# A change to a kernel

A Trainium2 kernel in Tile. Each change is traced through the code before it is run; then its result is given, and at the end why.

## The inputs

From the reference program:

~~~python
kernel_name = 'mk_perceiver_d1_seqx_r2_31ae89'
~~~

The reference program's inputs, by name, type and shape:

~~~text
x: float32 [16, 128, 512]
ctx_1024: float32 [16, 2048, 512]
L0_attn_Wq_down: float32 [512, 1024]
L0_attn_Wk_down: float32 [512, 1024]
L0_attn_Wv_down: float32 [512, 1024]
L0_attn_Wq_up_c: float32 [64, 16]
L0_attn_Wq_up_e: float32 [64, 16]
L0_attn_Wk_up_c: float32 [64, 16]
L0_attn_Wk_up_e: float32 [64, 16]
L0_attn_Wv_up: float32 [64, 32]
L0_attn_Wc: float32 [512, 512]
L0_ffn_Wr: float32 [8, 512]
L0_ffn_A: float32 [8, 64, 512]
L0_ffn_Bw: float32 [8, 512, 64]
~~~

## The kernel

This version passes the check below.

~~~python
import math
from contextlib import ExitStack
import numpy as np
import concourse.bass as bass
import concourse.tile as tile
from concourse import bacc, mybir
from concourse._compat import with_exitstack
from concourse.bass_utils import run_bass_kernel_spmd
F32 = mybir.dt.float32
I32 = mybir.dt.int32
U32 = mybir.dt.uint32
AF = mybir.ActivationFunctionType
ALU = mybir.AluOpType
AX = mybir.AxisListType
PSUM = bass.MemoryType.PSUM
P = 128
B, S, V, D = 16, 128, 2048, 512
H, L, DH = 16, 64, 32
DE = DH // 2
Q = P // 32
E, R = 8, 64
KC = D // P
VC = V // 512
HC = H // 4
TOP = 2
EPS = 1e-5
SCALE = 1.0 / math.sqrt(DH)
NEG = -1e30
C_ID, C_MASK, C_COS, C_SIN = 0, 128, 256, 384
C_ONE, C_TWO, C_ONER, C_TWOR, C_RANK, C_P = 514, 515, 516, 517, 518, 519
C_N = 520
PARTNERS = [i ^ 1 for i in range(DH)]
def constants():
    c = np.zeros((P, C_N), np.float32)
    c[:, C_ID : C_ID + P] = np.eye(P)
    c[:, C_MASK : C_MASK + P] = np.where(np.tril(np.ones((S, S), bool)), 0.0, NEG)
    inv = (1.0 / np.float32(10000.0) ** (np.arange(0, DE, 2, dtype=np.float32) / DE)).astype(np.float32)
    freqs = np.arange(S, dtype=np.float32)[:, None] * inv[None, :]
    emb = np.concatenate((freqs, freqs), axis=-1)
    cos, sin = np.ones((DH, S), np.float32), np.zeros((DH, S), np.float32)
    cos[DE:] = np.cos(emb).T
    sin[DE:] = np.sin(emb).T * np.tile(np.array([-1.0, 1.0], np.float32), DE // 2)[:, None]
    c[:, C_COS : C_COS + S] = np.tile(cos, (4, 1))
    c[:, C_SIN : C_SIN + S] = np.tile(sin, (4, 1))
    at = np.arange(P)
    c[:, C_ONE], c[:, C_TWO] = at < R, at >= R
    c[:, C_ONER], c[:, C_TWOR] = R * (at < R), R * (at >= R)
    c[:, C_RANK], c[:, C_P] = at % R, at
    return c
@with_exitstack
def perceiver_block(ctx: ExitStack, tc: tile.TileContext, io: dict, out: bass.AP):
    nc = tc.nc
    const = ctx.enter_context(tc.tile_pool(name="const", bufs=1))
    p1 = ctx.enter_context(tc.tile_pool(name="p1", bufs=1))
    p2 = ctx.enter_context(tc.tile_pool(name="p2", bufs=2))
    p3 = ctx.enter_context(tc.tile_pool(name="p3", bufs=3))
    p4 = ctx.enter_context(tc.tile_pool(name="p4", bufs=4))
    ps_sc = ctx.enter_context(tc.tile_pool(name="ps_sc", bufs=2, space=PSUM))
    ps_av = ctx.enter_context(tc.tile_pool(name="ps_av", bufs=2, space=PSUM))
    ps_acc = ctx.enter_context(tc.tile_pool(name="ps_acc", bufs=4, space=PSUM))
    dram = ctx.enter_context(tc.tile_pool(name="dram", bufs=2, space=bass.MemoryType.DRAM))
    cst = const.tile([P, C_N], F32, name="cst")
    nc.scalar.dma_start(cst[:, : C_MASK], io["consts"][:, : C_MASK])
    nc.gpsimd.dma_start(cst[:, C_MASK :], io["consts"][:, C_MASK :])
    ident = cst[:, C_ID : C_ID + P]
    ones = const.tile([P, P], F32, name="ones")
    nc.gpsimd.memset(ones, 1.0)
    mhalf = const.tile([P, 1], F32, name="mhalf")
    nc.gpsimd.memset(mhalf, -0.5)
    pT = const.tile([P, Q, H, 32], F32, name="pT")
    nc.gpsimd.memset(pT, 0.0)
    class InOrder:
        def __init__(self, engine):
            self.engine = engine
        def __getattr__(self, name):
            issue = getattr(self.engine, name)
            return lambda *args, **kwargs: tc.keep_in_program_order(issue(*args, **kwargs))
    pe, dve, act, pool, sp = map(InOrder, (nc.tensor, nc.vector, nc.scalar, nc.gpsimd, nc.sync))
    matmul, transpose, load = pe.matmul, pe.transpose, sp.dma_start
    def bank(of, tag, name):
        return of.tile([P, 512], F32, tag=tag, name=name)
    def column(at):
        return cst[:, at : at + 1]
    def early(b):
        return b < 2
    def late(b):
        return b >= B - 2
    class Norm:
        def __init__(self, src, name, n=P, tag="h", mixed=False, hT=None, by_act=False):
            self.src, self.name, self.n, self.tag, self.mixed, self.hT = src, name, n, tag, mixed, hT
            self.by_act = by_act
        def moments(self, later=False):
            n = self.n
            stats = p2.tile([P, 6], F32, tag="stats", name=f"st_{self.name}")[:n]
            dve.bn_stats(stats, self.src)
            self.mv = p2.tile([P, 2], F32, tag="mv", name=f"mv_{self.name}")[:n]
            dve.bn_aggr(self.mv, stats)
            return self if later else self.root()
        def root(self):
            n = self.n
            self.rstd = p2.tile([P, 1], F32, tag="rstd", name=f"rs_{self.name}")[:n]
            pool.tensor_scalar_add(self.rstd, self.mv[:, 1:2], EPS)
            pool.tensor_tensor(self.rstd, self.rstd, mhalf[:n], ALU.pow)
            if self.by_act:
                self.shift = p2.tile([P, 1], F32, tag="shift", name=f"sh_{self.name}")
                pool.tensor_scalar(
                    self.shift, self.mv[:, 0:1], self.rstd, -1.0, ALU.mult, ALU.mult
                )
            return self
        def rows(self):
            of = p2 if self.tag == "h" else p1
            self.h = of.tile([P, D], F32, tag=self.tag, name=f"{self.tag}_{self.name}")[: self.n]
            to, of = self.h, self.src
            if self.by_act:
                act.activation(to, of, AF.Identity, bias=self.shift, scale=self.rstd)
                return self
            if self.mixed:
                to = to.rearrange("p (c a j) -> p c a j", c=KC, j=Q)
                of = of.rearrange("p (c j a) -> p c a j", c=KC, j=Q)
            dve.tensor_scalar(to, of, self.mv[:, 0:1], self.rstd, ALU.subtract, ALU.mult)
            return self
        def turned(self):
            of, tag = self.hT
            self.hT = of.tile([P, Q, KC, 32], F32, tag=tag, name=f"{tag}_{self.name}")
            if self.mixed:
                tr = bank(ps_acc, "acc", f"tr_{self.name}")
                for c in range(KC):
                    transpose(tr[:, c * P : (c + 1) * P], self.h[:, c * P : (c + 1) * P], ident)
                act.copy(
                    self.hT.rearrange("p i c b -> p c i b"),
                    tr.rearrange("p (c i b) -> p c i b", c=KC, i=Q),
                )
                return self.hT
            t = p2.tile([P, Q, KC, 32], F32, tag="turn", name=f"turn_{self.name}")
            dve.transpose(
                t.rearrange("p j c b -> p c j b"),
                self.h.rearrange("p (c j a) -> p c j a", c=KC, j=Q),
            )
            d = dram.tile([P, Q, P], F32, tag="turn", name=f"d_{self.name}")
            sp.dma_start(d, t.rearrange("p j c b -> p j (c b)"))
            sp.dma_start(
                self.hT.rearrange("p i c b -> p i (c b)"),
                d.rearrange("(i a) j f -> (a j) i f", i=Q),
            )
            return self.hT
    w, down = {}, {}
    up = const.tile([P, 3, DH], F32, name="up")
    def load_weight(n, tag="ctxT"):
        down[n] = []
        for g in range(2):
            t = p4.tile([P, 4, D], F32, tag=tag, name=f"down_{n}_{g}")
            load(
                t, io[f"W{n}_downT"][g * 512 : (g + 1) * 512].rearrange("(a p) c -> p a c", p=P)
            )
            down[n].append(t)
    def fold_products(i, n, g):
        banks = [bank(ps_acc, "acc", f"fold_{n}_{g}_{j}") for j in range(2)]
        for a in range(4):
            for j, ps in enumerate(banks):
                rows = slice(j * L, (j + 1) * L)
                matmul(
                    ps[a * DH : (a + 1) * DH, :], up[rows, i, :], down[n][g][rows, a, :],
                    start=True, stop=True,
                )
        folded = []
        for j, ps in enumerate(banks):
            t = p2.tile([P, D], F32, tag=("h", "turn")[j], name=f"folded_{n}_{g}_{j}")
            (dve.tensor_copy if j else act.copy)(t, ps)
            folded.append(t)
        return folded
    def fold_turned(n, g, folded):
        if n not in w:
            w[n] = const.tile([P, KC, D], F32, name=f"w_{n}")
        by_head = w[n].rearrange("p c (g a j e) -> p c g a j e", g=2, a=4, j=2)
        for j, t in enumerate(folded):
            tr = bank(ps_sc, "sc", f"tr_fold_{n}_{g}_{j}")
            for c in range(KC):
                transpose(tr[:, c * P : (c + 1) * P], t[:, c * P : (c + 1) * P], ident)
            (dve.tensor_copy if j else act.copy)(
                by_head[:, :, g, :, j, :], tr.rearrange("p (c a e) -> p c a e", c=KC, a=4)
            )
    xs, turned_cts, cts = {}, {}, {}
    def load_x(b):
        if b < B:
            xs[b] = p3.tile([P, D], F32, tag="x", name=f"x_{b}")
            load(xs[b], io["x"][b])
    def load_turned(b, v):
        if b < B:
            t = p4.tile([P, KC, 512], F32, tag="ctxT", name=f"ctxT_{b}_{v}")
            load(t, io["ctxT"][b, v])
            turned_cts[b, v] = t
    def load_ctx(b, v):
        if b < B:
            t = p4.tile([P, 4, D], F32, tag="ctx", name=f"ctx_{b}_{v}")
            load(
                t, io["ctx"][b, v * 512 : (v + 1) * 512].rearrange("(p j) d -> p j d", j=4)
            )
            cts[b, v] = t
    norms, hTs = {}, {}
    mores, halves_of, state = {}, {}, {}
    scs, mxs, psc, parts, dens, rdens, avs, spreads, trs = ({} for _ in range(9))
    x1s, x2s, projected, partners, turned_qk, values, hTvs = ({} for _ in range(7))
    atts, ys, yTs, os_, routes, mids, ffns = ({} for _ in range(7))
    def norm1(b):
        norms[1, b] = Norm(xs[b], f"1_{b}", mixed=early(b), hT=(p2, "hT1"), by_act=b > 2).moments()
    def turn(n, b):
        hTs[n, b] = norms[n, b].turned()
    def score(b, v, js=range(4)):
        ct, hT = turned_cts[b, v], hTs[1, b]
        if 0 in js:
            psc[b, v] = bank(ps_sc, "sc", f"psc_{b}_{v}").rearrange("p (j t) -> p j t", j=4)
        ps = psc[b, v]
        for j in js:
            for c in range(KC):
                matmul(
                    ps[:, j, :], ct[:, c, j * P : (j + 1) * P], hT[:, :, c, :],
                    start=(c == 0), stop=(c == KC - 1),
                )
    def keep_score(b, v):
        if v == 0:
            scs[b] = p1.tile([P, VC, 4, S], F32, tag="blocks" if b == 1 else "sc", name=f"sc_{b}")
            mxs[b] = p1.tile([P, 4, S], F32, tag="mx", name=f"mx_{b}")
        sc, mx, ps = scs[b], mxs[b], psc.pop((b, v))
        act.copy(sc[:, v], ps)
        if 0 < v < VC - 1:
            dve.tensor_tensor(mx, ps, mx if v > 1 else sc[:, 0], ALU.max)
        if v == VC - 1:
            most = p1.tile([P, S], F32, tag="most", name=f"most_{b}")
            for to, in0, in1 in (
                (mx[:, 2:], ps[:, 2:], mx[:, 2:]), (ps[:, :2], ps[:, :2], mx[:, :2]),
                (mx[:, 3], ps[:, 1], mx[:, 3]), (ps[:, 0], ps[:, 0], mx[:, 2]), (most, ps[:, 0], mx[:, 3]),
            ):
                dve.tensor_tensor(to, in0, in1, ALU.max)
            mxs[b] = most
    def scored(b, v):
        score(b, v)
        keep_score(b, v)
    def turn_max(b):
        trs[b] = bank(ps_acc, "acc", f"tr_m_{b}")
        transpose(trs[b][:, :S], mxs.pop(b), ident)
    def most(b):
        nm = p2.tile([P, 1], F32, tag="nm", name=f"nm_{b}")
        dve.tensor_reduce(nm, trs.pop(b)[:, :S], AX.X, ALU.max, negate=True)
        trs[b] = nm
    def spread(b):
        spreads[b] = bank(ps_acc, "acc", f"spread_{b}")
        transpose(spreads[b][:, :S], trs.pop(b).to_broadcast([P, P]), ident)
    def less(b, v):
        sc = scs[b]
        dve.tensor_tensor(
            sc[:, v], sc[:, v], spreads[b][:, None, :S].to_broadcast([P, 4, S]), ALU.add
        )
    def power(b, v):
        act.activation(scs[b][:, v], scs[b][:, v], AF.Exp)
    def sums(b, by=dve):
        sc = scs[b]
        part = p1.tile([P, S], F32, tag="part", name=f"part_{b}")
        parts[b] = part
        if by_halves(b):
            of = halves_of[b]
            dve.tensor_reduce(
                part.rearrange("p (m t) -> p m t", m=2),
                of[:, :2].rearrange("p m v k t -> p m t (v k)"), AX.X, ALU.add,
            )
            return
        t = p1.tile([P, 4, S], F32, tag="first", name=f"sums_{b}")
        for v in range(1, VC):
            by.tensor_tensor(t, sc[:, v], t if v > 1 else sc[:, 0], ALU.add)
        by.tensor_tensor(t[:, :2], t[:, :2], t[:, 2:], ALU.add)
        by.tensor_tensor(part, t[:, 0], t[:, 1], ALU.add)
    HT, HD = S // 2, D // 2
    def by_halves(b):
        return 1 < b < B - 1
    def context_halves(b, v, by=pool):
        if not by_halves(b):
            return
        ct = cts[b, v]
        b11, b12, b21, b22 = (ct[:, 2 * k : 2 * k + 2, n * HD : (n + 1) * HD] for k in (0, 1) for n in (0, 1))
        more = p4.tile([P, 3, 2, HD], F32, tag="more", name=f"more_{b}_{v}")
        by.tensor_tensor(more[:, 1], b22, b12, ALU.subtract)
        by.tensor_tensor(b12, b12, b11, ALU.subtract)
        by.tensor_tensor(more[:, 0], b22, b12, ALU.subtract)
        by.tensor_tensor(more[:, 2], b21, more[:, 0], ALU.subtract)
        mores[b, v] = more
    def token_halves(b):
        sc = scs[b]
        a11, a12, a21, a22 = (
            sc[:, :, 2 * k : 2 * k + 2, m * HT : (m + 1) * HT] for m in (0, 1) for k in (0, 1)
        )
        t = p1.tile([P, 4, VC, 2, HT], F32, tag="blocks", name=f"blocks_{b}")
        pool.tensor_tensor(t[:, 0], a11, a12, ALU.add)
        dve.tensor_tensor(t[:, 1], a21, a22, ALU.add)
        dve.tensor_tensor(a21, a11, a21, ALU.subtract)
        dve.tensor_tensor(t[:, 2], t[:, 1], a11, ALU.subtract)
        pool.tensor_tensor(t[:, 3], t[:, 0], t[:, 1], ALU.subtract)
        halves_of[b] = t
    def attend_halves(b, v, parts=(0, 1)):
        sc, ct, more, t = scs[b], cts[b, v], mores[b, v], halves_of.get(b)
        if (v, parts[0]) == (0, 0):
            avs[b] = [bank(ps_av, "av", f"av_{b}_{i}") for i in range(2)]
        one, two = avs[b]
        low, high = slice(0, HT), slice(HT, S)
        left, right = slice(0, HD), slice(HD, D)
        of_k = []
        if 0 in parts:
            of_k = [(
                (low, left, one, sc[:, v, k, low], ct[:, k, left]),
                (high, left, two, sc[:, v, 2 + k, high], more[:, 2, k]),
            ) for k in range(2)]
        if 1 in parts:
            of_k += [(
                (low, left, two, sc[:, v, 2 + k, low], ct[:, 2 + k, left]),
                (high, left, one, t[:, 2, v, k], more[:, 0, k]),
                (low, right, two, t[:, 3, v, k], ct[:, 2 + k, right]),
                (high, right, two, t[:, 1, v, k], ct[:, k, right]),
            ) for k in range(2)]
        for k, products in enumerate(of_k):
            for at, cols, ps, tokens, features in products:
                matmul(
                    ps[at, cols], tokens, features,
                    start=(v == 0 and k % 2 == 0 and cols == left),
                    stop=(v == VC - 1 and k % 2 == 1 and cols == right),
                )
        if 1 in parts:
            for k, at in enumerate((low, high)):
                matmul(
                    one[at, right], sc[:, v, k, high], more[:, 1, k], start=False, stop=(v == VC - 1)
                )
    def attended(b):
        if not by_halves(b):
            return
        one, _ = avs[b]
        first = p1.tile([P, 2, HD], F32, tag="first", name=f"first_{b}")
        moved = p1.tile([P, 2, HD], F32, tag="moved", name=f"moved_{b}")
        act.copy(moved[HT:], one[:HT].rearrange("p (n d) -> p n d", n=2))
        act.copy(first[:HT, 0], one[:HT, :HD])
        state[b] = first, moved
    def halves_of_product(b):
        return (ps.rearrange("p (n d) -> p n d", n=2) for ps in avs[b])
    def begin_join(b):
        if not by_halves(b):
            return
        (one, two), (first, moved) = halves_of_product(b), state[b]
        dve.tensor_tensor(moved[HT:], one[HT:], moved[HT:], ALU.add)
        dve.tensor_tensor(two[HT:], two[HT:], moved[HT:, :1].to_broadcast([HT, 2, HD]), ALU.add)
        act.copy(first[:HT, 1], two[HT:, 1])
    def joined(b):
        if not by_halves(b):
            return
        (one, two), (first, moved) = halves_of_product(b), state.pop(b)
        dve.tensor_tensor(two[HT:], two[HT:], moved[HT:, 1:].to_broadcast([HT, 2, HD]), ALU.add)
        dve.tensor_tensor(two[:HT], two[:HT], first[:HT], ALU.add)
    def attend(b, v, parts=(0, 1)):
        if by_halves(b):
            return attend_halves(b, v, parts)
        if parts == (0,):
            return
        sc, ct = scs[b], cts[b, v]
        if v == 0:
            avs[b] = bank(ps_av, "av", f"av_{b}")
        for j in range(4):
            matmul(
                avs[b], sc[:, v, j, :], ct[:, j, :],
                start=(v == 0 and j == 0), stop=(v == VC - 1 and j == 3),
            )
    def whole(b):
        dens[b] = bank(ps_acc, "acc", f"den_{b}")
        transpose(dens[b][:, :P], parts.pop(b), ident)
    def portion(b):
        rdens[b] = p2.tile([P, 1], F32, tag="rden", name=f"rden_{b}")
        dve.tensor_reduce(rdens[b], dens.pop(b)[:, :P], AX.X, ALU.add)
        dve.reciprocal(rdens[b], rdens[b])
    def x1_of(b):
        of = avs.pop(b)
        if by_halves(b):
            of = of[1]
        x1s[b] = p2.tile([P, D], F32, tag="x1", name=f"x1_{b}")
        dve.scalar_tensor_tensor(x1s[b], of, rdens.pop(b), xs.pop(b), ALU.mult, ALU.add)
        norms[2, b] = Norm(x1s[b], f"2_{b}", mixed=b in (0, B - 1), hT=(p1, "hT2"), by_act=0 < b < B - 1).moments()
    def project(b, n, ms=range(HC)):
        hT = hTs[2, b]
        if 0 in ms:
            projected[n, b] = bank(ps_acc, "acc", f"{n}_{b}")
        ps = projected[n, b]
        for m in ms:
            for c in range(KC):
                matmul(
                    ps[:, m * P : (m + 1) * P], w[n][:, c, m * P : (m + 1) * P], hT[:, :, c, :],
                    start=(c == 0), stop=(c == KC - 1),
                )
    def rotate(b, n, by=pool):
        ps = projected.pop((n, b))
        partner = p1.tile([P, HC, S], F32, tag=f"{n}P", name=f"{n}P_{b}")
        dve.stream_shuffle(partner.rearrange("p c t -> p (c t)"), ps, PARTNERS)
        ps = ps.rearrange("p (c t) -> p c t", c=HC)
        dve.tensor_tensor(
            ps, ps, cst[:, None, C_COS : C_COS + S].to_broadcast([P, HC, S]), ALU.mult
        )
        by.tensor_tensor(
            partner, partner, cst[:, None, C_SIN : C_SIN + S].to_broadcast([P, HC, S]), ALU.mult
        )
        partners[n, b] = ps, partner
    def rotated(b, n):
        ps, partner = partners.pop((n, b))
        turned_qk[n, b] = p1.tile([P, HC, S], F32, tag=f"{n}T", name=f"{n}T_{b}")
        dve.tensor_tensor(turned_qk[n, b], ps, partner, ALU.add)
    def order_tokens(b, copy=pool.tensor_copy):
        hTvs[b] = p1.tile([P, KC, S], F32, tag="hTv", name=f"hTv_{b}")
        copy(
            hTvs[b].rearrange("p c (i b) -> p c i b", i=Q),
            hTs[2, b].rearrange("p i c b -> p c i b"),
        )
    def project_v(b):
        hT = hTvs.pop(b)
        ps = bank(ps_acc, "acc", f"v_{b}")
        for c in range(KC):
            matmul(ps, hT[:, c, :], w["v"][:, c, :], start=(c == 0), stop=(c == KC - 1))
        projected["v", b] = ps
    def keep_v(b):
        values[b] = p1.tile([P, D], F32, tag="vv", name=f"vv_{b}")
        act.copy(values[b], projected.pop(("v", b)))
    def compare(b):
        qT, kT = turned_qk.pop(("q", b)), turned_qk.pop(("k", b))
        pss = [
            bank(*((ps_sc, "sc") if j < 2 else (ps_acc, "acc")), f"pss_{b}_{j}") for j in range(4)
        ]
        for c in range(HC):
            for j, ps in enumerate(pss):
                of = slice(j * DH, (j + 1) * DH)
                matmul(
                    ps[:, c * S : (c + 1) * S], qT[of, c, :], kT[of, c, :], start=True, stop=True
                )
        atts[b] = (
            p1.tile([P, H, S], F32, tag="att", name=f"att_{b}"),
            p2.tile([P, H], F32, tag="nmx", name=f"nmx_{b}"),
            p2.tile([P, H], F32, tag="sm", name=f"sm_{b}"),
            p2.tile([P, H], F32, tag="rsm", name=f"rsm_{b}"),
            pss,
        )
    def powers(b, g):
        att, nmx, sm, rsm, pss = atts[b]
        hs = slice(4 * g, 4 * g + 4)
        dve.scalar_tensor_tensor(
            att[:, hs, :],
            pss[g].rearrange("p (h t) -> p h t", h=4), SCALE,
            cst[:, None, C_MASK : C_MASK + S].to_broadcast([P, 4, S]),
            ALU.mult, ALU.add,
        )
        dve.tensor_reduce(nmx[:, hs], att[:, hs, :], AX.X, ALU.max, negate=True)
        for i in range(hs.start, hs.stop):
            act.activation(
                att[:, i, :], att[:, i, :], AF.Exp,
                bias=nmx[:, i : i + 1], accum_out=sm[:, i : i + 1],
            )
    def divided(b, g, by=pool):
        att, nmx, sm, rsm, pss = atts[b]
        hs = slice(4 * g, 4 * g + 4)
        dve.reciprocal(rsm[:, hs], sm[:, hs])
        if by is act:
            for i in range(hs.start, hs.stop):
                act.activation(att[:, i, :], att[:, i, :], AF.Copy, scale=rsm[:, i : i + 1])
            return
        by.tensor_tensor(
            att[:, hs, :], att[:, hs, :], rsm[:, hs, None].to_broadcast([P, 4, S]), ALU.mult
        )
    def turn_probs(b, i):
        att = atts[b][0]
        for j in range(i + 1):
            dve.transpose(
                pT[j * 32 : (j + 1) * 32, i], att[i * 32 : (i + 1) * 32, :, j * 32 : (j + 1) * 32]
            )
    def turn_heads(b, g):
        att = atts[b][0]
        tr = bank(ps_acc, "acc", f"tr_p_{b}_{g}")
        for k in range(4):
            transpose(tr[:, k * P : (k + 1) * P], att[:, 4 * g + k, :], ident)
        act.copy(
            pT[:, :, 4 * g : 4 * g + 4, :].rearrange("p i h b -> p h i b"),
            tr.rearrange("p (h i b) -> p h i b", h=4, i=Q),
        )
    def heads(b):
        vv = values[b]
        ys[b] = bank(ps_acc, "acc", f"y_{b}")
        for c in range(HC):
            for j in range(4):
                at, n = c * P + j * DH, 4 * j + c
                matmul(
                    ys[b][j * DH : (j + 1) * DH, c * P : (c + 1) * P],
                    vv[:, at : at + DH], pT[:, :, n, :], start=True, stop=True,
                )
    def keep_heads(b):
        yTs[b] = p1.tile([P, HC, S], F32, tag="yT", name=f"yT_{b}")
        act.copy(yTs[b], ys.pop(b).rearrange("p (c t) -> p c t", c=HC))
    def join(b, cs=range(HC)):
        yT = yTs[b]
        if 0 in cs:
            os_[b] = bank(ps_acc, "acc", f"o_{b}")
        for c in cs:
            matmul(os_[b], yT[:, c, :], w["c"][:, c, :], start=(c == 0), stop=(c == HC - 1))
    def x2_of(b, later=False):
        x2s[b] = p2.tile([P, D], F32, tag="x2", name=f"x2_{b}")
        dve.tensor_tensor(x2s[b], os_.pop(b), x1s[b], ALU.add)
        norms[3, b] = Norm(x2s[b], f"3_{b}", mixed=late(b), hT=(p2, "hT3"), by_act=b < B - 2).moments(later)
    def rows(n, b):
        norms[n, b].rows()
    def residual(b):
        x2, h = x2s[b], norms[3, b].h
        if late(b):
            x2 = x2.rearrange("p (c j a) -> p c a j", c=KC, j=Q)
            h = h.rearrange("p (c a j) -> p c a j", c=KC, j=Q)
        pool.tensor_tensor(x2, x2, h, ALU.add)
    def small(b, n, tag, dtype=F32):
        return p2.tile([P, n], dtype, tag=f"g_{tag}", name=f"g_{tag}_{b}")
    parts_of, logits, chosen = {}, {}, {}
    def shares(b, first=None):
        share, part = small(b, E * KC, "share"), small(b, E, "part")
        share = share.rearrange("p (e c) -> p e c", e=E)
        if first is None:
            first = hTs[3, b][:, 0, :, 0]
        (dve if late(b) else pool).tensor_tensor(
            share, w["r"].rearrange("p c e -> p e c"),
            first[:, None, :].to_broadcast([P, E, KC]), ALU.mult,
        )
        dve.tensor_reduce(part, share, AX.X, ALU.add)
        parts_of[b] = part
    def logit(b):
        logits[b] = bank(ps_acc, "acc", f"lg_{b}")
        matmul(logits[b][:, :E], ones, parts_of.pop(b), start=True, stop=True)
    def choose(b):
        z, top, best = small(b, E, "z"), small(b, 8, "top"), small(b, 8, "best", U32)
        dve.tensor_copy(z, logits.pop(b)[:, :E])
        dve.max(top, z)
        dve.max_index(best, top, z)
        at, row, picked = small(b, TOP, "at"), small(b, 1, "row"), small(b, 1, "rows", I32)
        blocks = small(b, TOP, "blocks", I32)
        dve.tensor_copy(at, best[:, :TOP])
        by = dve if late(b) else pool
        by.tensor_scalar(blocks, at, float(P), column(C_P), ALU.mult, ALU.add)
        by.tensor_scalar(row, at[:, 1:2], column(C_TWOR), column(C_RANK), ALU.mult, ALU.add)
        by.tensor_scalar(picked, at[:, 0:1], column(C_ONER), row, ALU.mult, ALU.add)
        nm, ex = small(b, 1, "nm"), small(b, 1, "ex")
        dve.tensor_scalar_mul(nm, top[:, 0:1], -1.0)
        act.activation(ex, top[:, 1:2], AF.Exp, bias=nm)
        chosen[b] = blocks, picked, ex
    def fetch(b):
        blocks, picked, ex = chosen[b]
        spare = b == B - 1
        each = p1.tile(
            [P, TOP, KC * R], F32, tag="blocks" if spare else "each", name=f"each_{b}"
        )
        for i in range(TOP):
            pool.indirect_dma_start(
                each[:, i, :], None, io["A"],
                bass.IndirectOffsetOnAxis(ap=blocks[:, i : i + 1], axis=0),
            )
        wb = p1.tile([P, D], F32, tag="first" if spare else "wb", name=f"wb_{b}")
        pool.indirect_dma_start(
            wb, None, io["BT"], bass.IndirectOffsetOnAxis(ap=picked, axis=0)
        )
        routes[b] = each, wb
    def gate(b):
        blocks, picked, ex = chosen.pop(b)
        dn, gate = small(b, 1, "dn"), small(b, 1, "gate")
        dve.tensor_scalar_add(dn, ex, 1.0)
        dve.reciprocal(dn, dn)
        dve.tensor_scalar(gate, ex, column(C_TWO), column(C_ONE), ALU.mult, ALU.add)
        dve.tensor_scalar(gate, gate, dn, None, ALU.mult)
        chosen[b] = gate
    def column_of(row, name):
        tr = bank(ps_acc, "acc", f"tr_{name}")
        for c in range(KC):
            matmul(tr[:, c : c + 1], row[:, c * P : (c + 1) * P], ones[:1, :1], start=True, stop=True)
        return tr[:, :KC]
    def first_value(b):
        column = column_of(values[b][:1, :], f"v0_{b}")
        v0 = small(b, KC, "v0")
        dve.tensor_copy(v0, column)
        state["v0"] = v0
    def first_joined(b):
        acc, v0 = bank(ps_acc, "acc", f"o0_{b}"), state["v0"]
        for c in range(KC):
            matmul(acc[:1, :], v0[:, c : c + 1], w["c"][:, c, :], start=(c == 0), stop=(c == KC - 1))
        row = p1.tile([1, D], F32, tag="moved", name=f"row_{b}")
        dve.tensor_tensor(row, acc[:1, :], x1s[b][:1, :], ALU.add)
        state["h"] = Norm(row, f"row_{b}", 1, "mx", mixed=True).moments()
    def first_turned(b):
        state["h"].rows()
    def first_shares(b):
        shares(b, column_of(state["h"].h, f"row_{b}"))
    paired = {}
    def pair(b):
        paired[b] = p1.tile([P, KC, TOP, R], F32, tag="moved", name=f"paired_{b}")
        act.copy(paired[b].rearrange("p c i r -> p i c r"), routes[b][0].rearrange("p i (c r) -> p i c r", c=KC))
    def middle(b):
        each, wb = routes[b]
        ps = bank(ps_acc, "acc", f"mid_{b}")
        for c in range(KC):
            if b in paired:
                matmul(
                    ps[:, :S], paired[b][:, c].rearrange("p i r -> p (i r)"), hTs[3, b][:, :, c, :],
                    start=(c == 0), stop=(c == KC - 1),
                )
                continue
            for i in range(TOP):
                matmul(
                    ps[i * R : (i + 1) * R, :S], each[:, i, c * R : (c + 1) * R],
                    hTs[3, b][:, :, c, :], start=(c == 0), stop=(c == KC - 1),
                )
        mids[b] = p2.tile([P, S], F32, tag="mid", name=f"mid_{b}")
        act.activation(mids[b], ps[:, :S], AF.Copy, scale=chosen.pop(b))
    def widen(b, cols=slice(0, D)):
        ffns[b] = bank(ps_acc, "acc", f"ffn_{b}_{cols.start}")
        matmul(ffns[b][:, cols], mids[b], routes[b][1][:, cols], start=True, stop=True)
    def end(b, cols=slice(0, D)):
        res = x2s[b]
        dve.tensor_tensor(res[:, cols], ffns[b][:, cols], res[:, cols], ALU.add)
        (sp if late(b) else pool).dma_start(out[b][:, cols], res[:, cols])
    def opened(b):
        norm1(b)
        rows(1, b)
        turn(1, b)
    def softened(b):
        turn_max(b)
        most(b)
    def shifted(b):
        spread(b)
        for v in range(VC):
            less(b, v)
            power(b, v)
        sums(b)
    load_x(0)
    load_turned(0, 0)
    load_x(1)
    for v in range(1, VC):
        load_turned(0, v)
    load_turned(1, 0)
    load_ctx(0, 0)
    load_turned(1, 1)
    load_turned(1, 2)
    load_ctx(0, 1)
    load_turned(1, 3)
    load_ctx(0, 2)
    load_ctx(0, 3)
    load(up, io["up"])
    norm1(0)
    warm = bank(ps_acc, "acc", "warm")
    for i in range(8):
        matmul(warm[:, :P], ones, ones, start=True, stop=True)
    rows(1, 0)
    turn(1, 0)
    score(0, 0)
    norm1(1)
    rows(1, 1)
    keep_score(0, 0)
    scored(0, 1)
    turn(1, 1)
    scored(0, 2)
    scored(0, 3)
    scored(1, 0)
    softened(0)
    scored(1, 1)
    shifted(0)
    scored(1, 2)
    scored(1, 3)
    load_weight("q")
    load_weight("k")
    attend(0, 0)
    attend(0, 1)
    softened(1)
    load_weight("v", "ctx")
    attend(0, 2)
    whole(0)
    portion(0)
    spread(1)
    for v in range(VC):
        less(1, v)
        power(1, v)
    attend(0, 3)
    load_x(2)
    load_x(3)
    for v in (0, 1):
        load_ctx(1, v)
    for v in (0, 1):
        load_turned(2, v)
    for v in (2, 3):
        load_ctx(1, v)
    for v in (2, 3):
        load_turned(2, v)
    w["c"] = const.tile([P, KC, D], F32, name="w_c")
    load(w["c"], io["Wc"].rearrange("(c p) n -> p c n", p=P))
    w["r"] = const.tile([P, KC, E], F32, name="w_r")
    load(w["r"], io["WrT"].rearrange("(c p) n -> p c n", p=P))
    halves = [(i, n, g) for i, n in enumerate(("q", "k", "v")) for g in range(2)]
    ready = None
    for at, (i, n, g) in enumerate(halves):
        folded = fold_products(i, n, g)
        if ready:
            fold_turned(*ready)
        ready = (n, g, folded)
        if at == 0:
            x1_of(0)
        if at == 1:
            rows(2, 0)
        if at == 3:
            turn(2, 0)
            order_tokens(0)
    fold_turned(*ready)
    sums(1)
    norm1(2)
    rows(1, 2)
    turn(1, 2)
    for b in range(B - 2):
        l, a, s = b - 1, b + 1, b + 2
        if b:
            turn_max(a)
            most(a)
            x2_of(l)
        project(b, "q", [0, 1])
        if b:
            spread(a)
            for v in range(VC):
                less(a, v)
                power(a, v)
            load_x(s + 1)
            load_turned(s, 3)
        order_tokens(b, act.copy)
        if b:
            rows(3, l)
        project(b, "q", [2, 3])
        rotate(b, "q")
        project(b, "k")
        rotate(b, "k")
        if b:
            turn(3, l)
        project_v(b)
        keep_v(b)
        rotated(b, "q")
        rotated(b, "k")
        attend(a, 0, (0,))
        compare(b)
        attend(a, 1, (0,))
        if by_halves(a):
            token_halves(a)
        powers(b, 0)
        attend(a, 0, (1,))
        powers(b, 1)
        if b:
            shares(l)
        context_halves(a, 3)
        powers(b, 2)
        divided(b, 0)
        attend(a, 1, (1,))
        powers(b, 3)
        if b:
            logit(l)
        divided(b, 1)
        load_ctx(a + 1, 0)
        load_ctx(a + 1, 1)
        attend(a, 2)
        load_ctx(a + 1, 2)
        divided(b, 2)
        if b:
            sums(a)
        divided(b, 3, act)
        if b:
            choose(l)
            fetch(l)
            residual(l)
        if s + 1 < B:
            norm1(s + 1)
        attend(a, 3)
        load_ctx(a + 1, 3)
        whole(a)
        attended(a)
        turn_probs(b, 0)
        begin_join(a)
        if b:
            gate(l)
        turn_probs(b, 1)
        joined(a)
        portion(a)
        x1_of(a)
        score(s, 0)
        load_turned(s + 1, 0)
        keep_score(s, 0)
        turn_probs(b, 2)
        if b:
            pair(l)
        rows(2, a)
        score(s, 1)
        load_turned(s + 1, 1)
        keep_score(s, 1)
        turn(2, a)
        turn_probs(b, 3)
        if s + 1 < B:
            rows(1, s + 1)
            turn(1, s + 1)
        context_halves(a + 1, 0)
        context_halves(a + 1, 1)
        score(s, 2)
        load_turned(s + 1, 2)
        if b:
            middle(l)
        keep_score(s, 2)
        score(s, 3)
        heads(b)
        if b:
            widen(l)
            end(l)
        keep_heads(b)
        context_halves(a + 1, 2)
        keep_score(s, 3)
        join(b)
    y, z = B - 2, B - 1
    l = y - 1
    turn_max(z)
    most(z)
    x2_of(l)
    project(y, "q", [0])
    rows(3, l)
    spread(z)
    for v in range(VC):
        less(z, v)
        power(z, v)
    project(y, "q", [1, 2, 3])
    order_tokens(y)
    turn(3, l)
    residual(l)
    rotate(y, "q")
    project(y, "k")
    rotated(y, "q")
    rotate(y, "k")
    attend(z, 0)
    rotated(y, "k")
    attend(z, 1)
    compare(y)
    sums(z, pool)
    powers(y, 0)
    powers(y, 1)
    attend(z, 2)
    powers(y, 2)
    whole(z)
    powers(y, 3)
    portion(z)
    divided(y, 0)
    attend(z, 3)
    x1_of(z)
    project_v(y)
    keep_v(y)
    shares(l)
    logit(l)
    divided(y, 1)
    rows(2, z)
    turn(2, z)
    order_tokens(z)
    choose(l)
    fetch(l)
    turn_heads(y, 0)
    turn_heads(y, 1)
    divided(y, 2, dve)
    divided(y, 3, dve)
    project(z, "q")
    rotate(z, "q", dve)
    rotated(z, "q")
    gate(l)
    turn_heads(y, 2)
    turn_heads(y, 3)
    project(z, "k")
    rotate(z, "k", dve)
    rotated(z, "k")
    heads(y)
    keep_heads(y)
    project_v(z)
    keep_v(z)
    compare(z)
    powers(z, 0)
    first_value(z)
    powers(z, 1)
    powers(z, 2)
    divided(z, 0)
    powers(z, 3)
    first_joined(z)
    middle(l)
    join(y)
    first_turned(z)
    divided(z, 1)
    turn_heads(z, 0)
    first_shares(z)
    divided(z, 2, dve)
    logit(z)
    choose(z)
    fetch(z)
    turn_heads(z, 1)
    turn_heads(z, 2)
    divided(z, 3, dve)
    x2_of(y)
    turn_heads(z, 3)
    widen(l)
    end(l)
    heads(z)
    keep_heads(z)
    rows(3, y)
    turn(3, y)
    shares(y)
    join(z, [0, 1])
    logit(y)
    join(z, [2, 3])
    choose(y)
    fetch(y)
    gate(z)
    gate(y)
    x2_of(z)
    residual(y)
    rows(3, z)
    middle(y)
    widen(y)
    turn(3, z)
    residual(z)
    end(y)
    middle(z)
    for at in (0, D // 2):
        widen(z, slice(at, at + D // 2))
        end(z, slice(at, at + D // 2))
def up_weights(p):
    up = [np.concatenate((p[f"W{n}_up_c"], p[f"W{n}_up_e"]), axis=1) for n in ("q", "k")]
    up = np.stack(up + [p["Wv_up"]], axis=1)
    return np.concatenate((up, up))
def kernel(**inputs):
    def laid(a):
        return np.ascontiguousarray(a)
    p = {k.removeprefix("L0_attn_").removeprefix("L0_ffn_"): np.asarray(v) for k, v in inputs.items()}
    mixed = np.arange(P).reshape(Q, 32).T.reshape(P)
    order = (np.arange(KC)[:, None] * P + mixed).reshape(D)
    arrays = {
        "x": laid(p["x"]),
        "ctx": laid(p["ctx_1024"]),
        "ctxT": laid(
            p["ctx_1024"][:, :, order].reshape(B, VC, P, 4, KC, P).transpose(0, 1, 5, 4, 3, 2)
        ).reshape(B, VC, P, KC, 512),
        "Wq_downT": laid(p["Wq_down"].T[:, order]),
        "Wk_downT": laid(p["Wk_down"].T[:, order]),
        "Wv_downT": laid(p["Wv_down"].T[:, order]),
        "up": laid(up_weights(p)),
        "Wc": laid(p["Wc"]),
        "WrT": laid(p["Wr"].T[order]),
        "A": laid(p["A"][:, :, order].reshape(E, R, KC, P).transpose(0, 3, 2, 1)).reshape(E * P, KC * R),
        "BT": laid(p["Bw"].transpose(0, 2, 1).reshape(E * R, D)),
        "consts": constants(),
    }
    nc = bacc.Bacc("TRN2", target_bir_lowering=False, num_devices=1, dynamic_dma_scratch_size=8192)
    io = {
        n: nc.dram_tensor(f"in_{n}_dram", a.shape, F32, kind="ExternalInput").ap()
        for n, a in arrays.items()
    }
    out = nc.dram_tensor("out_0_dram", (B, S, D), F32, kind="ExternalOutput").ap()
    with tile.TileContext(nc) as tc:
        perceiver_block(tc, io, out)
    r = run_bass_kernel_spmd(nc, [{f"in_{n}_dram": a for n, a in arrays.items()}], core_ids=[0])
    return r.results[0]["out_0_dram"]
~~~

## The check

Each version is built for the chip and then run in the instruction-level simulator with its race detector on. The run must end, and the outputs must be finite and agree with the reference within bounds. A version can fail by a data race, a semaphore race, a deadlock, NaN or inf, wrong values, a read of memory that it has not written, or a refusal by the build. The simulator fills memory that was never written with NaN and refuses most reads of bytes that still belong to an earlier tile. Tile gives a tile its slot at its first write; tiles of one tag take their slots in the order in which the code first writes them, while other ready work may be reordered; a deadlock over slots is found when the kernel is built. The race detector takes semaphore waits and drains, with what follows from them, as order. Queue order serves between TensorE's matmuls and transposes, except in the row-tile case below; on another engine it does not order a compute instruction's write after an earlier compute instruction's read, whatever the distance. It also counts as data races, when nothing orders them, two engines on one PSUM bank and 32-partition quadrant, reads included; two matmuls from different row tiles of one tiling mode into one bank and quadrant; and two Pool instructions in which different Q7 cores both read or both write the same 16 partitions, the cores being counted from each operand's start partition. A wait on an engine's compute instruction covers its earlier compute instructions. Most reads of SBUF or PSUM bytes last written under another tensor's name are refused, padding included.

## Change 1, to the kernel above

~~~diff
--- before.py
+++ after.py
@@ -417,7 +417,8 @@
             matmul(ps, hT[:, c, :], w["v"][:, c, :], start=(c == 0), stop=(c == KC - 1))
         projected["v", b] = ps
     def keep_v(b):
-        values[b] = p1.tile([P, D], F32, tag="vv", name=f"vv_{b}")
+        of, tag = (p2, "hT1") if b == B - 1 else (p1, "vv")
+        values[b] = of.tile([P, D], F32, tag=tag, name=f"vv_{b}")
         act.copy(values[b], projected.pop(("v", b)))
     def compare(b):
         qT, kT = turned_qk.pop(("q", b)), turned_qk.pop(("k", b))
@@ -431,7 +432,7 @@
                     ps[:, c * S : (c + 1) * S], qT[of, c, :], kT[of, c, :], start=True, stop=True
                 )
         atts[b] = (
-            p1.tile([P, H, S], F32, tag="att", name=f"att_{b}"),
+            p1.tile([P, H, S], F32, tag="sc" if b == B - 1 else "att", name=f"att_{b}"),
             p2.tile([P, H], F32, tag="nmx", name=f"nmx_{b}"),
             p2.tile([P, H], F32, tag="sm", name=f"sm_{b}"),
             p2.tile([P, H], F32, tag="rsm", name=f"rsm_{b}"),
@@ -469,18 +470,19 @@
             dve.transpose(
                 pT[j * 32 : (j + 1) * 32, i], att[i * 32 : (i + 1) * 32, :, j * 32 : (j + 1) * 32]
             )
-    def turn_heads(b, g):
+    ACC, AV, SC = (ps_acc, "acc"), (ps_av, "av"), (ps_sc, "sc")
+    def turn_heads(b, g, of=ACC, copy=act.copy):
         att = atts[b][0]
-        tr = bank(ps_acc, "acc", f"tr_p_{b}_{g}")
+        tr = bank(*of, f"tr_p_{b}_{g}")
         for k in range(4):
             transpose(tr[:, k * P : (k + 1) * P], att[:, 4 * g + k, :], ident)
-        act.copy(
+        copy(
             pT[:, :, 4 * g : 4 * g + 4, :].rearrange("p i h b -> p h i b"),
             tr.rearrange("p (h i b) -> p h i b", h=4, i=Q),
         )
-    def heads(b):
+    def heads(b, of=ACC):
         vv = values[b]
-        ys[b] = bank(ps_acc, "acc", f"y_{b}")
+        ys[b] = bank(*of, f"y_{b}")
         for c in range(HC):
             for j in range(4):
                 at, n = c * P + j * DH, 4 * j + c
@@ -498,17 +500,17 @@
         for c in cs:
             matmul(os_[b], yT[:, c, :], w["c"][:, c, :], start=(c == 0), stop=(c == HC - 1))
     def x2_of(b, later=False):
-        x2s[b] = p2.tile([P, D], F32, tag="x2", name=f"x2_{b}")
+        x2s[b] = (p3 if b == B - 1 else p2).tile([P, D], F32, tag="x" if b == B - 1 else "x2", name=f"x2_{b}")
         dve.tensor_tensor(x2s[b], os_.pop(b), x1s[b], ALU.add)
         norms[3, b] = Norm(x2s[b], f"3_{b}", mixed=late(b), hT=(p2, "hT3"), by_act=b < B - 2).moments(later)
     def rows(n, b):
         norms[n, b].rows()
-    def residual(b):
+    def residual(b, by=pool):
         x2, h = x2s[b], norms[3, b].h
         if late(b):
             x2 = x2.rearrange("p (c j a) -> p c a j", c=KC, j=Q)
             h = h.rearrange("p (c a j) -> p c a j", c=KC, j=Q)
-        pool.tensor_tensor(x2, x2, h, ALU.add)
+        by.tensor_tensor(x2, x2, h, ALU.add)
     def small(b, n, tag, dtype=F32):
         return p2.tile([P, n], dtype, tag=f"g_{tag}", name=f"g_{tag}_{b}")
     parts_of, logits, chosen = {}, {}, {}
@@ -531,35 +533,40 @@
         dve.tensor_copy(z, logits.pop(b)[:, :E])
         dve.max(top, z)
         dve.max_index(best, top, z)
-        at, row, picked = small(b, TOP, "at"), small(b, 1, "row"), small(b, 1, "rows", I32)
-        blocks = small(b, TOP, "blocks", I32)
+        at, blocks = small(b, TOP, "at"), small(b, TOP, "blocks", I32)
         dve.tensor_copy(at, best[:, :TOP])
-        by = dve if late(b) else pool
-        by.tensor_scalar(blocks, at, float(P), column(C_P), ALU.mult, ALU.add)
-        by.tensor_scalar(row, at[:, 1:2], column(C_TWOR), column(C_RANK), ALU.mult, ALU.add)
-        by.tensor_scalar(picked, at[:, 0:1], column(C_ONER), row, ALU.mult, ALU.add)
-        nm, ex = small(b, 1, "nm"), small(b, 1, "ex")
-        dve.tensor_scalar_mul(nm, top[:, 0:1], -1.0)
-        act.activation(ex, top[:, 1:2], AF.Exp, bias=nm)
-        chosen[b] = blocks, picked, ex
+        (dve if late(b) else pool).tensor_scalar(blocks, at, float(P), column(C_P), ALU.mult, ALU.add)
+        ex = small(b, 1, "ex")
+        act.activation(ex, top[:, 0:1], AF.Exp, bias=top[:, 1:2], scale=-1.0)
+        chosen[b] = at, blocks, ex
+    def pick(b):
+        at = chosen[b][0]
+        row, picks[b] = small(b, 1, "row"), small(b, 1, "rows", I32)
+        pool.tensor_scalar(row, at[:, 1:2], column(C_TWOR), column(C_RANK), ALU.mult, ALU.add)
+        pool.tensor_scalar(picks[b], at[:, 0:1], column(C_ONER), row, ALU.mult, ALU.add)
     def fetch(b):
-        blocks, picked, ex = chosen[b]
-        spare = b == B - 1
+        fetch_in(b)
+        pick(b)
+        fetch_out(b)
+    def fetch_in(b):
         each = p1.tile(
-            [P, TOP, KC * R], F32, tag="blocks" if spare else "each", name=f"each_{b}"
+            [P, TOP, KC * R], F32, tag="blocks" if b == B - 1 else "each", name=f"each_{b}"
         )
         for i in range(TOP):
             pool.indirect_dma_start(
                 each[:, i, :], None, io["A"],
-                bass.IndirectOffsetOnAxis(ap=blocks[:, i : i + 1], axis=0),
+                bass.IndirectOffsetOnAxis(ap=chosen[b][1][:, i : i + 1], axis=0),
             )
-        wb = p1.tile([P, D], F32, tag="first" if spare else "wb", name=f"wb_{b}")
+        routes[b] = [each]
+    def fetch_out(b):
+        wb = p1.tile([P, D], F32, tag="first" if b == B - 1 else "wb", name=f"wb_{b}")
         pool.indirect_dma_start(
-            wb, None, io["BT"], bass.IndirectOffsetOnAxis(ap=picked, axis=0)
-        )
-        routes[b] = each, wb
+            wb, None, io["BT"], bass.IndirectOffsetOnAxis(ap=picks.pop(b), axis=0)
+        )
+        routes[b].append(wb)
+    picks = {}
     def gate(b):
-        blocks, picked, ex = chosen.pop(b)
+        at, blocks, ex = chosen.pop(b)
         dn, gate = small(b, 1, "dn"), small(b, 1, "gate")
         dve.tensor_scalar_add(dn, ex, 1.0)
         dve.reciprocal(dn, dn)
@@ -582,7 +589,7 @@
             matmul(acc[:1, :], v0[:, c : c + 1], w["c"][:, c, :], start=(c == 0), stop=(c == KC - 1))
         row = p1.tile([1, D], F32, tag="moved", name=f"row_{b}")
         dve.tensor_tensor(row, acc[:1, :], x1s[b][:1, :], ALU.add)
-        state["h"] = Norm(row, f"row_{b}", 1, "mx", mixed=True).moments()
+        state["h"] = Norm(row, f"row_{b}", 1, "mx", mixed=True).moments(later=True)
     def first_turned(b):
         state["h"].rows()
     def first_shares(b):
@@ -609,11 +616,11 @@
         mids[b] = p2.tile([P, S], F32, tag="mid", name=f"mid_{b}")
         act.activation(mids[b], ps[:, :S], AF.Copy, scale=chosen.pop(b))
     def widen(b, cols=slice(0, D)):
-        ffns[b] = bank(ps_acc, "acc", f"ffn_{b}_{cols.start}")
-        matmul(ffns[b][:, cols], mids[b], routes[b][1][:, cols], start=True, stop=True)
+        ffns[b, cols.start] = bank(ps_acc, "acc", f"ffn_{b}_{cols.start}")
+        matmul(ffns[b, cols.start][:, cols], mids[b], routes[b][1][:, cols], start=True, stop=True)
     def end(b, cols=slice(0, D)):
         res = x2s[b]
-        dve.tensor_tensor(res[:, cols], ffns[b][:, cols], res[:, cols], ALU.add)
+        dve.tensor_tensor(res[:, cols], ffns[b, cols.start][:, cols], res[:, cols], ALU.add)
         (sp if late(b) else pool).dma_start(out[b][:, cols], res[:, cols])
     def opened(b):
         norm1(b)
@@ -773,9 +780,9 @@
         whole(a)
         attended(a)
         turn_probs(b, 0)
+        if b:
+            gate(l)
         begin_join(a)
-        if b:
-            gate(l)
         turn_probs(b, 1)
         joined(a)
         portion(a)
@@ -824,103 +831,110 @@
         power(z, v)
     project(y, "q", [1, 2, 3])
     order_tokens(y)
+    rotate(y, "q")
     turn(3, l)
-    residual(l)
-    rotate(y, "q")
     project(y, "k")
     rotated(y, "q")
     rotate(y, "k")
     attend(z, 0)
     rotated(y, "k")
+    compare(y)
+    powers(y, 0)
     attend(z, 1)
-    compare(y)
+    powers(y, 1)
+    residual(l)
+    shares(l)
     sums(z, pool)
-    powers(y, 0)
-    powers(y, 1)
+    powers(y, 2)
     attend(z, 2)
-    powers(y, 2)
+    logit(l)
+    powers(y, 3)
+    divided(y, 0)
+    choose(l)
+    divided(y, 1)
     whole(z)
-    powers(y, 3)
+    fetch(l)
+    attend(z, 3)
     portion(z)
-    divided(y, 0)
-    attend(z, 3)
     x1_of(z)
     project_v(y)
     keep_v(y)
-    shares(l)
-    logit(l)
-    divided(y, 1)
     rows(2, z)
     turn(2, z)
     order_tokens(z)
-    choose(l)
-    fetch(l)
+    gate(l)
+    divided(y, 2, dve)
+    divided(y, 3, dve)
     turn_heads(y, 0)
     turn_heads(y, 1)
-    divided(y, 2, dve)
-    divided(y, 3, dve)
     project(z, "q")
-    rotate(z, "q", dve)
+    rotate(z, "q")
+    turn_heads(y, 2, AV, dve.tensor_copy)
+    project(z, "k")
     rotated(z, "q")
-    gate(l)
-    turn_heads(y, 2)
-    turn_heads(y, 3)
-    project(z, "k")
-    rotate(z, "k", dve)
+    rotate(z, "k")
+    project_v(z)
+    keep_v(z)
     rotated(z, "k")
+    compare(z)
+    turn_heads(y, 3, AV)
+    powers(z, 0)
+    first_value(z)
     heads(y)
     keep_heads(y)
-    project_v(z)
-    keep_v(z)
-    compare(z)
-    powers(z, 0)
-    first_value(z)
     powers(z, 1)
     powers(z, 2)
     divided(z, 0)
     powers(z, 3)
+    divided(z, 1)
     first_joined(z)
+    join(y)
+    divided(z, 2)
+    state["h"].root()
+    turn_heads(z, 0, AV)
+    turn_heads(z, 1, AV)
+    divided(z, 3, dve)
+    x2_of(y)
+    turn_heads(z, 2, AV)
+    turn_heads(z, 3, AV)
+    first_turned(z)
     middle(l)
-    join(y)
-    first_turned(z)
-    divided(z, 1)
-    turn_heads(z, 0)
+    heads(z)
+    keep_heads(z)
     first_shares(z)
-    divided(z, 2, dve)
+    rows(3, y)
+    join(z, [0])
     logit(z)
     choose(z)
-    fetch(z)
-    turn_heads(z, 1)
-    turn_heads(z, 2)
-    divided(z, 3, dve)
-    x2_of(y)
-    turn_heads(z, 3)
+    turn(3, y)
+    fetch_in(z)
+    pick(z)
+    join(z, [1, 2])
+    shares(y)
+    logit(y)
+    join(z, [3])
+    choose(y)
+    fetch_in(y)
+    x2_of(z)
     widen(l)
-    end(l)
-    heads(z)
-    keep_heads(z)
-    rows(3, y)
-    turn(3, y)
-    shares(y)
-    join(z, [0, 1])
-    logit(y)
-    join(z, [2, 3])
-    choose(y)
-    fetch(y)
+    rows(3, z)
+    turn(3, z)
+    fetch_out(z)
+    pick(y)
+    fetch_out(y)
     gate(z)
     gate(y)
-    x2_of(z)
-    residual(y)
-    rows(3, z)
+    residual(z, dve)
+    residual(y, dve)
+    middle(z)
     middle(y)
-    widen(y)
-    turn(3, z)
-    residual(z)
-    end(y)
-    middle(z)
+    end(l)
     for at in (0, D // 2):
         widen(z, slice(at, at + D // 2))
+    widen(y)
+    for at in (0, D // 2):
         end(z, slice(at, at + D // 2))
+    end(y)
 def up_weights(p):
     up = [np.concatenate((p[f"W{n}_up_c"], p[f"W{n}_up_e"]), axis=1) for n in ("q", "k")]
     up = np.stack(up + [p["Wv_up"]], axis=1)
~~~

### Trace

1. Hunks in order.
- `keep_v`: `vv_15` moves to p2 tag `hT1`. `compare`: `att_15` moves to p1 tag `sc`.
- `turn_heads` and `heads` take a PSUM pool, and `turn_heads` a copy engine.
- `x2_of`: `x2_15` moves to p3 tag `x`. `residual` gets an engine.
- `choose`: no `nm`; the exp takes `bias=top[:, 1:2], scale=-1.0`. `pick`, `fetch_in` and `fetch_out` are split out; `routes[b]` becomes a list.
- `first_joined` defers `root()`. `ffns` is keyed by column start.
- Loop: `gate(l)` goes before `begin_join(a)`. Tail (y=14, z=15, l=13): a large reorder.

2. `vv_15`. Shape [P,512] fp32 is 2 KiB, and hT1 is [P,4,4,32], also 2 KiB, with two slots. The last hT1 tiles are `hT1_14` and `hT1_15`; `hT1_14` is read last in `score(14, 3)`, in trip b=12. `keep_v(z)` is far behind that. The old `vv` slot then keeps `vv_14`, which is now needed: `heads(y)` comes after `keep_v(z)`. With one `vv` slot that order would have tied ACT's write to a later PE read; the new tag removes the tie.

3. `att_15` in `sc`: H*S = 2048 floats, VC*4*S = 2048 floats, one slot. The last readers of `sc_15` are `attend(z, 0..3)` and `sums(z, pool)`. The first write of `att_15` is in `powers(z, 0)`, after `attend(z, 3)`. `att_14` is live until `turn_heads(y, 3, AV)`, which the text places after `compare(z)` but before `powers(z, 0)`; separate tags make this independent.

4. `x2_15` in `x`: three slots, `x_13`, `x_14`, `x_15`. `x_13` was consumed by `x1_of(13)` in trip b=12. The move is needed because `x2_13` is now read by `end(l)` after `x2_of(z)`; p2 `x2` holds only `x2_13` and `x2_14`. No third tile of that tag is requested after them.

5. `choose`: the old value was exp(top1 − top0); the new one is exp(−1·top0 + top1), the same. ScalarE computes `func(scale * in + bias)` with a per-partition pointer bias, as the Trainium skill (ScalarE: Activation LUTs) states. `top` is fp32 in SBUF, written by `dve.max`. Legal.

6. Is every name set before it is used? `pick` reads `chosen[b][0]` and so must precede `gate`, which pops the triple. Loop: `fetch(l)`, then `gate(l)`. Tail: `pick(z)`, `fetch_in(y)`, `pick(y)`, then `gate(z)`, `gate(y)`. `middle` unpacks `each, wb = routes[b]`, so it needs `fetch_out` first: `fetch_out(z)` and `fetch_out(y)` both precede `middle(z)`. `picks = {}` is bound before any call. `ACC` is bound before `def turn_heads` takes it as a default. `widen` and `end` agree on `cols.start` (0 and 256).

7. Small p2 tags, two slots, in the order 13, 15, 14. `at_14` needs `at_13` free: `pick(l)` is long past. `gate_14` needs `gate_13`: read in `middle(l)`, earlier. `mid_14` needs `mid_13`: read in `widen(l)`, earlier. `g_rows`: `rows_14` at `pick(y)` needs `rows_13`, read by `fetch(l)`. `g_ex`: `ex_13` is read in `gate(l)`, before `choose(z)`.

8. Gather buffers, one slot each. `each_14` needs `middle(l)` finished; `fetch_in(y)` is later in the text. `wb_14` needs `widen(l)`; `fetch_out(y)` is later. `each_15` is in `blocks`, whose last user `blocks_14` ended with trip b=13. `wb_15` is in `first`, last used by `sums(z, pool)`. So the Pool queue (`fetch_in(z)`, `pick(z)`, `fetch_in(y)`, `fetch_out(z)`, `pick(y)`, `fetch_out(y)`) waits only on instructions earlier in the text.

9. Norm tiles. `stats` and `mv` order: 2_z, row, 3_y, 3_z. `mv_3_y` needs `mv_2_z`, read in `rows(2, z)`. `mv_3_z` needs `mv_row`, read in `first_turned(z)`, which comes before `x2_of(z)`. `rstd_row` is written by `state["h"].root()` ahead of `x2_of(y)` and `first_turned`; same order. With `by_act` false, no `shift` is made. Tag `h`: `h_3_13` is read last by `residual(l)`, now before `rows(2, z)`; then come `h_2_15`, `h_3_14` and `h_3_15`. `h_3_15` replaces `h_2_15`, done at `turn(2, z)`, so both tiles that the late residuals need are live.

10. PSUM `acc`, four slots, could the reorder hang? `compare(y)` holds pss2 and pss3; `lg_13` comes after `powers(y, 2)`, so two are live. `q_15`, `k_15` and `v_15` together make three, all freed by `rotated(z, "q")`, `keep_v(z)` and `rotated(z, "k")` before `compare(z)`. Then pss2, pss3, `tr_v0` and `y_14` make four at most; `tr_v0` is freed by the copy to `v0`, which precedes `heads(y)`. Later: `o0_15`, then `o_14`, `mid_13`, `y_15`, the row column, `o_15`, `lg_15`, `tr_3_14`, `lg_14`; only `o_15` spans others. `ffn_13` spans `tr_3_15`, `mid_15` and `mid_14`: four at most, with earlier ones already freed. After `end(l)`, two halves of ffn_15 and `ffn_14` make three. No first write waits on a later reader.

11. PSUM `av`, two slots: `av_15` ends at `x1_of(z)`; then six `tr_p` tiles roll, each with its copy immediately after it. `sc` banks for `compare(z)` were freed by `powers(y, 0)` and `powers(y, 1)`.

12. Does pT mix batches? All four `turn_heads(y, ...)` precede `heads(y)`, which precedes `turn_heads(z, 0, AV)`. The copies sit on ACT and, once, DVE, on disjoint head ranges, and Tile orders each against the matmul reads. The DVE copy reads PSUM and writes fp32 SBUF: legal. Each product head is divided first: `divided(y, 2, dve)` and `divided(y, 3, dve)` precede `turn_heads(y, 0)`, and `divided(z, 2)` and `divided(z, 3, dve)` precede their turns.

13. Other one-slot tags. `yT_15` follows `join(y)`. `hTv_15` follows `project_v(y)`. `hT2_15` follows all of `project(y, ...)` and `order_tokens(y)`. `qT_15` and `kT_15` follow `compare(y)`; `qP` and `kP` follow `rotated(y, ...)`. `rotate(z, ...)` on Pool touches only SBUF `partner` and `cst`, so the rule that GpSimd has no PSUM access holds. `moved` gets `row_15` after trip 13's paired tile was read in `middle(12)`.

14. Late residuals in place: `rows(3, z)` and bn_stats read `x2` before `residual(z, dve)`; `end` follows. `rows(3, y)` likewise. `ffn_13` plus `x2_13`: `residual(l)` has run. Values are unchanged.

15. `gate(l)` in the loop: `ex` comes from ACT before `attended(a)`'s copies, so DVE waits on earlier work only.

16. Weighing: nothing found breaks. The riskiest new access is `vv_15` in a score buffer along with the delayed `heads(y)`; the release of `hT1_14` at `score(14, 3)` closes it. Next riskiest is `wb_14` behind `widen(l)`, closed by their text order. A pass is expected; the remaining risk is a slot cycle in the tail not counted here.

Verdict before the run: it passes the check (chance of passing: 88 in 100).

### Result

The version passed the check. It also gave the right result on a Trainium2 chip.

## Why change 1 passed

A near version deadlocked:

~~~text
DeadlockException: Deadlock detected!
Tile vv_15_7334 (needed by I-7335, InstTensorCopy from kernel.py::77) is waiting for a slot of tag 'vv' of pool 'p1' (bufs=1); all of that tag's slots are held by vv_14_7244.
If the tiles on a line above must be live at the same time, raise bufs= for their tag or give some of them another tag.
  line 956, in kernel: with tile.TileContext(nc) as tc:
~~~

From that version to this one (the hunks that bear on the fault; 6 others are left out):

~~~diff
--- before.py
+++ after.py
@@ -418,5 +418,6 @@
         projected["v", b] = ps
     def keep_v(b):
-        values[b] = p1.tile([P, D], F32, tag="vv", name=f"vv_{b}")
+        of, tag = (p2, "hT1") if b == B - 1 else (p1, "vv")
+        values[b] = of.tile([P, D], F32, tag=tag, name=f"vv_{b}")
         act.copy(values[b], projected.pop(("v", b)))
     def compare(b):
~~~

The place most easily broken is `keep_v(z)`, now ahead of `heads(y)`. In the starting kernel `heads(y)` and `keep_heads(y)` came before `project_v(z)` and `keep_v(z)`, so `vv_14` had been read before `vv_15` needed its one `vv` slot. In the new tail that order is gone, and `(p2, "hT1") if b == B - 1 else (p1, "vv")` gives `vv_15` a slot elsewhere. The two `hT1` slots last served `hT1_14` and `hT1_15`, whose scores are issued in trips b=12 and b=13, long before.

The near version kept `p1.tile([P, D], F32, tag="vv", ...)`. Its message names the pair: `vv_15` waits for the slot of tag `vv` (bufs=1), held by `vv_14`. The rest of the cycle is likely this. `vv_14` is released only after `heads(y)`. Those matmuls read `pT`, which `turn_heads(y, 3, AV)` fills with its default `act.copy`. That copy is issued on ACT after the `act.copy` in `keep_v(z)`, and `keep_in_program_order` holds it there. So ACT's copy waits for a matmul that needs a later ACT copy.

The deciding rule comes from the task's statement on slots and from the message: a tile takes its slot at its first write, and a slot cycle is found at the build. The Trainium skill is not needed for it.

The trace in hindsight. The forecast was right. Step 2 decided it: it saw that `heads(y)` now follows `keep_v(z)`, that a single `vv` slot would tie ACT's write to a later PE read, and that the `hT1` slots are free by then. It did not follow the tie round to the later ACT copy in `turn_heads(y, 3, AV)`, which likely closes the near version's cycle.

The counts recheck: 16*128 = 4*4*128 = 2048 floats in step 3, six `tr_p` tiles on `av` in step 11, and a peak of four `acc` banks in step 10.

The result settles the doubt left in step 16 about an uncounted slot cycle in the tail. The right result on the chip comes from its own run. No step rested on left-out lines.

To carry over. When a reorder puts the first write of a one-slot tile before the last read of its predecessor, check whether that read depends on work queued behind the write on the same in-order engine, and whether the tile's new tag has a slot that is already free.
